# A change to a kernel

A Trainium2 kernel in raw Bass. Each change is traced through the code before it is run; then its result is given, and at the end why.

## The inputs

From the reference program:

~~~python
kernel_name = 'mk_decoder_preln_d1_seqx_r4_38fb36'
~~~

The reference program's inputs, by name, type and shape:

~~~text
x: float32 [8, 256, 256]
ctx_1024: float32 [8, 256, 256]
L0_attn_WA: float32 [256, 256]
L0_attn_WB: float32 [256, 256]
L0_attn_WAf: float32 [256, 256]
L0_attn_WBf: float32 [256, 256]
L0_attn_w1: float32 [1, 256]
L0_attn_w2: float32 [1, 256]
L0_attn_b: float32 [1]
L0_attn_Wc: float32 [1, 256]
L0_xattn_Wq: float32 [256, 256]
L0_xattn_Wk: float32 [256, 256]
L0_xattn_Wv: float32 [256, 256]
L0_ffn_norm_scale: float32 [256]
L0_ffn_w_router: float32 [8, 256]
L0_ffn_w_up: float32 [8, 1408, 256]
L0_ffn_w_down: float32 [8, 256, 704]
~~~

## The kernel

This version passes the check below. Parts that the changes do not touch are left out, as marked.

~~~python
import concourse.bass as bass
from concourse import mybir
from contextlib import ExitStack
P = 128
NBATCH = 8
SEQ = 256
D = 256
NT = NBATCH * SEQ // P
NE = 8
H = 704
HA = 512
HB = H - HA
NH = 6
HLAST = H - (NH - 1) * P
NHS = 2 * NH - 1
UPC = 2 * 2 * H
DNC = NH * D
DNH = DNC // 2
UP_SHIFT = 3 * H
# ... lines 20 to 25 left out
XSCALE = 1024.0
# ... lines 27 to 31 left out
                  (("before", P), ("key", NT * NE), ("restart", P), ("steps", P), ("tileno", 40 * NE),
                   ("column", P), ("starts", NSLOT), ("tokno", 2 * NT), ("padrow", 1))):
# ... lines 34 to 39 left out
def build(nc, x, ctxT, wproj, wproj2, w1, w2, gbias, wq, wk, wv, nscale, wr, wup, wdn, consts, consts_b, consts2, xrow_hbm, out):
    fp32, fp16, bf16, i32 = mybir.dt.float32, mybir.dt.float16, mybir.dt.bfloat16, mybir.dt.int32
    ALU, ACT, AX = mybir.AluOpType, mybir.ActivationFunctionType, mybir.AxisListType
    ds = bass.ds
    (at_const, n_const), (at_const_b, n_const_b), (at_route, n_route) = const_layout()
    ctx = ExitStack()
    with ctx:
# ... lines 47 to 50 left out
        expert_w = sb("expert_w", [P, NE * (UPC + DNC) + DN_SHIFT])
        up_raw = expert_w[:, UP_SHIFT:UP_SHIFT + NE * UPC]
        up_w = expert_w[:, 0:NE * UPC].bitcast(fp16)
        dn_raw = expert_w[:, NE * UPC:NE * (UPC + DNC)]
        dn_w = expert_w[:, NE * UPC + DN_SHIFT:NE * (UPC + DNC) + DN_SHIFT].bitcast(fp16)
        pad_zero = expert_w[:, NE * (UPC + DNC):NE * (UPC + DNC) + D]
        dn_squares = expert_w[:, NE * (UPC + DNC) + DN_SHIFT - DNC // 2:NE * (UPC + DNC) + DN_SHIFT].bitcast(bf16)
        assert UP_SHIFT <= 2 * DNC and D + DNC // 2 <= DN_SHIFT
        rows = sb("rows", [P, NT, D])
# ... lines 60 to 67 left out
        arena = sb("arena", [P, 8104])
# ... lines 69 to 90 left out
        ns_s = view(front, o + 1536, 2)
# ... lines 92 to 104 left out
        mv3 = view(small, 48, 2, 2, 2)
# ... lines 106 to 113 left out
        ve3 = view(small, o, 2, 2, 2)
        r34 = view(small, o + 8, 2, 2, 2)
# ... lines 116 to 122 left out
        up_scale = view(small, o + 4 * NE, 2 * NE)
# ... lines 124 to 131 left out
        squares = view(arena, 4112 + 2 * W1, 2 * H // 2).bitcast(bf16)
# ... lines 133 to 141 left out
        xn = view(arena, 4480, 2, D)
        sk = view(arena, 4992, 2, D)
# ... lines 144 to 146 left out
        assert 5504 + 512 <= o and 4112 + 2 * W1 + H <= 5332 and o + 2048 <= 8104
# ... lines 148 to 176 left out
        sg = view(arena, 1728, H)
        hh = view(arena, 2432, H)
        hT = view(arena, 3136, H).bitcast(fp16).rearrange("p (c n) -> p c n", c=NHS)
        yt = view(arena, 3904, 2, D)
        hs = view(arena, 4416, H).bitcast(fp16)
        hs_high, hs_low_tail, hs_low4, hs_low = hs[:, 0:H], hs[:, H:H + HLAST], hs[:, H + HLAST:H + HLAST + P], hs[:, 2 * H - HA:2 * H]
# ... lines 183 to 188 left out
        s_dnw = [sem(f"down_weights_loaded_{e}") for e in range(NE)]
        s_dn_early = [sem("down_weights_0_loaded_early"), sem("down_weights_1_loaded_early")]
# ... lines 191 to 193 left out
        s_hi, s_lo = sem("weights_high_ready"), sem("weights_low_ready")
# ... lines 195 to 219 left out
        s_st3, s_mv3, s_ve3, s_r34 = sem("sums3_ready"), sem("mean_var3_ready"), sem("var_eps3_ready"), sem("scales3_ready")
        s_pp = sem("pool_step")
        s_s, s_x2s, s_out0 = sem("skip_ready"), sem("x2_plus_skip_ready"), sem("skip_stored")
        s_xh, s_xl, s_xn = sem("xn_high_ready"), sem("xn_low_ready"), sem("xn_ready")
# ... lines 224 to 249 left out
            for s, v in waits:
                eng.wait_ge(s, v)
            nc.vector.tensor_copy(spare[:, 0:1], spare[:, 0:1])
        def live(r, d, n):
            return 0 <= r - d < n
        def steps(eng, step, n, lo, hi):
            for t in range(lo):
                step(t // 2, t % 2, t)
            if hi > lo:
                with eng.Fori(lo // 2, hi // 2) as it:
                    step(it, 0, lo)
# ... lines 261 to 279 stand in the diff
        def dn_part(m, low):
            at_m = m * DNC + (0 if low else DNH)
            return dn_w[:, at_m:at_m + DNH]
        def dn_raw_part(m):
            return dn_raw[:, m * DNH:(m + 1) * DNH]
        def dn_at(w0, c, low):
            at_c = (c // 3) * DNC + (0 if low else DNH) + (c % 3) * D
            return dn_w[:, ds(w0 + at_c, D)]
        @block.sync
        def _(sp):
            def load_x(b):
                sp.dma_start(rows[:, 2 * b:2 * b + 2, :], x[b].rearrange("(j p) n -> p j n", p=P)).then_inc(s_x[b], 16)
            load_x(0)
            sp.dma_start(cst[:, :], consts).then_inc(s_cst, 16)
            for dst, src in ((w1_s, w1.partition_broadcast(P)), (w2_s, w2.partition_broadcast(P)), (wb_s[:, :, 0:D], wproj),
                             (wbf_s[:, :, 0:D], wproj2), (gb_s, gbias.partition_broadcast(P)), (ns_s, nscale)):
                sp.dma_start(dst, src).then_inc(s_fw, 16)
            def load_up(e):
                sp.dma_start(up_raw[:, e * UPC:(e + 1) * UPC], wup[e]).then_inc(s_upw[e], 16)
# ... lines 299 to 304 left out
                load_up(e)
            def load_ctx(b, slot):
                sp.dma_start(cT[:, slot], ctxT[ds(b, 1)].rearrange("o (c p) n -> p (o c) n", p=P)).then_inc(s_c[slot], 16)
            load_ctx(0, 0)
            load_ctx(1, 1)
            for dst, src in ((wk_s, wk), (wq_s, wq), (wv_s, wv), (wr_s, wr)):
                sp.dma_start(dst, src).then_inc(s_fwb, 16)
            sp.dma_start(cst_b[:, :], consts_b).then_inc(s_cstb, 16)
            def load_down(e, place, landed):
                tail = place * DNC + (NH - 1) * D
                sp.dma_start(dn_raw[:, place * DNC:tail], wdn[e][:, 0:(NH - 1) * D]).then_inc(landed, 16)
# ... lines 316 to 331 stand in the diff
                if r == NBATCH:
                    sp.wait_ge(s_V, NBATCH)
                    sp.dma_start(cst2, consts2).then_inc(s_cst2, 16)
                if live(r, 3, NBATCH):
                    b, _, _ = at(it, k, 3)
                    sp.wait_ge(s_xl, b + 1)
                    sp.dma_start(xrow_hbm[ds(b * SEQ, SEQ), 0:D].rearrange("(j p) n -> p j n", p=P),
                                 xrow_f[:, :].rearrange("p (j n) -> p j n", j=2)).then_inc(s_row, 16)
                    sp.wait_ge(s_x2s, b + 1)
                    sp.dma_start(out[ds(b * SEQ, SEQ), :].rearrange("(j p) n -> p j n", p=P), rows[:, ds(b * 2, 2), :]).then_inc(s_out0, 16)
            steps(sp, step_b, B_STEPS[0], B_STEPS[0], B_STEPS[0])
            sp.wait_ge(s_lo, 2 * NE)
            for e in (1, 0):
                load_down(e, e, s_dnw[e])
            sp.wait_ge(s_prob, 1)
            sp.dma_start(xrow_hbm[:, D:XROW].rearrange("(j p) n -> p j n", p=P), ex).then_inc(s_probs, 16)
        @block.scalar
        def _(act):
            act.wait_ge(s_cst, 16)
            nc.scalar.activation(ident16[:, :], ident, ACT.Copy).then_inc(s_sc, 1)
            def square(it, k, r, c):
                if live(r, 2, NE):
                    e = r - 2
                    if c == 0:
# ... lines 356 to 362 stand in the diff
                    act.wait_ge(s_fw, 96)
                if live(r, 1, NBATCH):
                    b, _, slot = at(it, k, 1)
                    act.wait_ge(s_nb1, b + 1)
                    if r >= 3:
                        act.wait_ge(s_P, b - 1)
                        act.wait_ge(s_xu, b - 1)
                        act.wait_ge(s_uw, b - 1)
                    for j in range(2):
                        last = nc.scalar.activation(ut[:, 2 * slot + j, 0:D], rows[:, ds(b * 2 + j, 1), :].squeeze(1), ACT.Identity,
                                                    bias=nb1[:, slot, j:j + 1], scale=rstd1[:, slot, j:j + 1])
                    last.then_inc(s_u, 1)
                square(it, k, r, 0)
                if live(r, 1, NBATCH):
# ... lines 377 to 380 left out
                    nc.scalar.activation(uT[:, 2 * slot:2 * slot + 2, 1:SEQ],
                                         bank[slot][:, :].rearrange("p (c n) -> p c n", c=2)[:, :, 1:SEQ],
                                         ACT.Copy).then_inc(s_uT, 1)
                square(it, k, r, 1)
                if live(r, 2, NBATCH):
                    b, _, slot = at(it, k, 2)
                    act.wait_ge(s_gb, b + 1)
                    act.wait_ge(s_P, b + 1)
                    for j in range(2):
                        last = nc.scalar.activation(gam[:, slot, j:j + 1], bank[2 + 2 * slot + j][:, D:D + 1],
                                                    ACT.Sigmoid, bias=gate_bias[:, slot, j:j + 1])
# ... lines 392 to 404 stand in the diff
                else:
                    place, landed = n, s_dnw[n]
                act.wait_ge(landed, 48)
                if n:
                    act.wait_ge(s_sqd, n)
                nc.scalar.activation(dn_squares, dn_raw[:, place * DNC:(place + 1) * DNC], ACT.Square, scale=1.0 / WSCALE,
                                     accum_out=sqd[:, n:n + 1]).then_inc(s_sqd, 1)
            def down_high(first, last):
                for n in range(first, last):
                    m = 2 * NE - 1 - n
                    if n == 0:
                        act.wait_ge(s_dscl, 2)
                        act.wait_ge(s_pad, 16)
                        act.wait_ge(s_sqd, NE)
                    if m % 2 or n == 0:
                        act.wait_ge(s_dnw[m // 2], 48)
                    if n >= 2:
                        act.wait_ge(s_dlo, n - 1)
                    nc.scalar.activation(dn_part(m, 0), dn_raw_part(m), ACT.Copy,
                                         scale=dn_scale[:, m // 2:m // 2 + 1]).then_inc(s_dhi, 1)
            def xn_high(b):
                if not isinstance(b, int) or b > 0:
# ... lines 427 to 434 stand in the diff
                    if r >= 4:
                        act.wait_ge(s_x2s, b)
                    for j in range(2):
                        last = nc.scalar.activation(sk[:, j], rows[:, ds(b * 2 + j, 1), :].squeeze(1), ACT.Identity,
                                                    bias=nb3[:, slot, j:j + 1], scale=r34[:, slot, 0, j:j + 1])
                    last.then_inc(s_s, 1)
                if live(r, 0, NBATCH):
                    b, _, _ = at(it, k, 0)
                    act.wait_ge(s_nb2, b + 1)
                    if r >= 1:
                        act.wait_ge(s_tr2, b)
                    for j in range(2):
                        last = nc.scalar.activation(u2[:, j], rows[:, ds(b * 2 + j, 1), :].squeeze(1), ACT.Identity,
                                                    bias=nb2[:, ds(b * 2 + j, 1)], scale=rstd2[:, ds(b * 2 + j, 1)])
                    last.then_inc(s_u2, 1)
                if live(r, 1, NBATCH):
# ... lines 451 to 456 left out
                    nc.scalar.activation(vt[:, slot], bank[4][:, :].rearrange("p (c n) -> p c n", c=2),
                                         ACT.Copy).then_inc(s_vt, 1)
                if live(r, 0, NBATCH):
                    b, _, _ = at(it, k, 0)
                    act.wait_ge(s_tr2, b + 1)
                    if r >= 1:
                        act.wait_ge(s_Q, b)
                    nc.scalar.activation(u2T, bank[0][:, :].rearrange("p (c n) -> p c n", c=2),
                                         ACT.Copy).then_inc(s_u2T, 1)
                if r in (2, 3):
# ... lines 467 to 474 stand in the diff
                    nc.scalar.activation(xnT, bank[1][:, :].rearrange("p (c n) -> p c n", c=2),
                                         ACT.Copy).then_inc(s_xnT, 1)
                    if r < NBATCH + 2:
# ... lines 478 to 505 stand in the diff
            def step_e(it, k, r):
                if live(r, 3, NSLOT):
                    i, _, slot = at(it, k, 3)
                    act.wait_ge(s_y, i + 1)
                    act.wait_ge(s_ps, i + 1)
                    if r >= 5:
                        act.wait_ge(s_add, 16 * i - 16)
                    nc.scalar.activation(yt[:, slot], bank[7][:, 0:D], ACT.Copy, scale=pair_scale[:, ds(i, 1)]).then_inc(s_yt, 1)
                if live(r, 1, NSLOT):
                    i, _, slot = at(it, k, 1)
                    e = act.snap(act.value_load(tile_e[0:1, ds(i, 1)], min_val=0, max_val=NE - 1))
# ... lines 517 to 519 left out
                    nc.scalar.activation(sg[:, 0:HA], bank[0][:, 0:HA], ACT.Silu, scale=descale[:, ds(e, 1)]).then_inc(s_sg, 1)
                if live(r, 2, NSLOT):
# ... lines 522 to 525 left out
                    nc.scalar.activation(hT[:, 8:NHS], hT_bank[1], ACT.Copy).then_inc(s_hTb, 1)
                if live(r, 0, NSLOT):
# ... lines 528 to 530 left out
                        act.wait_ge(s_up, 3 * i - 3)
                    nc.scalar.activation(xsT[:, slot], rowsT_bank, ACT.Copy).then_inc(s_xsT, 1)
                if live(r, 1, NSLOT):
                    i, _, slot = at(it, k, 1)
                    act.wait_ge(s_h, 2 * i + 1)
                    if r >= 2:
                        act.wait_ge(s_trh, i)
                    nc.scalar.activation(hs_high[:, 0:HA], hh[:, 0:HA], ACT.Copy).then_inc(s_hhi, 1)
                    act.wait_ge(s_up, 3 * i + 3)
                    if r >= 2:
                        act.wait_ge(s_h, 2 * i)
# ... lines 542 to 549 stand in the diff
            pool.memset(uT[:, :, 0:1], 0.0)
            pool.memset(uT[:, :, SEQ:SEQ + 1], 0.0).then_inc(s_zero, 1)
            pool.memset(pad_zero[:, :], 0.0).then_inc(s_zero, 1)
            pool.wait_ge(s_zero, 2)
            pool.dma_start(out[PADROW:PADROW + P, :], pad_zero[:, :]).then_inc(s_pad, 16)
            pool.wait_ge(s_cst, 16)
            mhalf, minus = const("mhalf"), const("minus")
            def step_a(it, k, r):
                if live(r, 0, NBATCH):
                    b, _, slot = at(it, k, 0)
                    pool.wait_ge(s_ve, b + 1)
                    nc.gpsimd.tensor_tensor(rstd1[:, slot], ve1[:, slot], mhalf[:, 0:2], ALU.pow).then_inc(s_rstd, 1)
                    pool.wait_ge(s_rstd, 2 * b + 1)
                    nc.gpsimd.tensor_tensor(nb1[:, slot], mv1[:, slot, :, 0], rstd1[:, slot], ALU.mult).then_inc(s_rstd, 1)
# ... lines 564 to 566 left out
                    nc.gpsimd.tensor_tensor(nb1[:, slot], nb1[:, slot], minus[:, 0:2], ALU.mult).then_inc(s_nb1, 1)
                if live(r, 1, NBATCH):
# ... lines 569 to 571 left out
                    nc.gpsimd.tensor_tensor(rows[:, ds(b * 2, 2), :], rows[:, ds(b * 2, 2), :], ut[:, 2 * slot:2 * slot + 2, 0:D],
                                            ALU.add).then_inc(s_xu, 1)
                if r >= NBATCH:
# ... lines 575 to 578 left out
                    nc.gpsimd.tensor_tensor(nb2[:, lo:hi], mean2[:, lo:hi], rstd2[:, lo:hi], ALU.mult).then_inc(s_rstd2, 1)
                    pool.wait_ge(s_rstd2, 2 * m + 2)
                    nc.gpsimd.tensor_tensor(nb2[:, lo:hi], nb2[:, lo:hi], minus[:, 0:hi - lo], ALU.mult).then_inc(s_nb2, (hi - lo) // 2)
            steps(pool, step_a, *A_STEPS)
            pool.wait_ge(s_scl, 2)
            nc.gpsimd.tensor_tensor(inv_fro, fro, mhalf[:, 0:NE], ALU.pow).then_inc(s_scl, 1)
            def step_b(it, k, r):
                if r == NBATCH + 1:
                    pool.wait_ge(s_dscl, 1)
                    nc.gpsimd.tensor_tensor(dn_scale, dfro, mhalf[:, 0:NE], ALU.pow).then_inc(s_dscl, 1)
                if live(r, 1, NBATCH):
                    b, _, slot = at(it, k, 1)
                    for n, (bank_read, rotated, dst) in enumerate(((s_rk, s_kr, kr), (s_rq, s_qr, qr))):
                        pool.wait_ge(bank_read, b + 1)
                        if n and r >= 3:
                            pool.wait_ge(s_xn, b - 1)
                        nc.gpsimd.tensor_tensor(dst[:, slot], dst[:, slot], rot[:, n], ALU.add).then_inc(rotated, 1)
                if live(r, 3, NBATCH):
                    b, _, _ = at(it, k, 3)
                    if r > NBATCH:
                        pool.wait_ge(s_xn, r - 2)
                    nc.gpsimd.tensor_tensor(rows[:, ds(b * 2, 2), :], sk, rows[:, ds(b * 2, 2), :], ALU.add).then_inc(s_x2s, 1)
                    pool.wait_ge(s_xh, b + 1)
# ... lines 602 to 608 stand in the diff
                    nc.gpsimd.tensor_tensor(nb3[:, slot], mv3[:, slot, :, 0], r34[:, slot, 0], ALU.mult).then_inc(s_pp, 1)
                    pool.wait_ge(s_pp, 2 * b + 2)
                    nc.gpsimd.tensor_tensor(nb3[:, slot], nb3[:, slot], minus[:, 0:2], ALU.mult).then_inc(s_r34, 1)
            steps(pool, step_b, *B_STEPS)
            pool.wait_ge(s_rd, TILE_LINKS)
            nc.gpsimd.tensor_tensor(marks, in_tile, route("tokno").unsqueeze(2).broadcast_to([P, 2 * NT, NSLOT]),
                                    ALU.mult).then_inc(s_mark, 1)
            pool.wait_ge(s_out0, 16 * NBATCH)
            pool.wait_ge(s_pad, 16)
            pool.wait_ge(s_row, 16 * NBATCH)
            pool.wait_ge(s_probs, 16)
# ... lines 620 to 628 left out
            for i in range(NSLOT):
# ... lines 630 to 632 left out
                pool.indirect_dma_start(out=out, in_=yt[:, i % 2], in_offset=None,
                                        out_offset=bass.IndirectOffsetOnAxis(ap=add_idx[:, i:i + 1], axis=0),
                                        compute_op=ALU.add).then_inc(s_add, 16)
# ... lines 636 to 639 left out
        def _(dve):
# ... lines 641 to 645 left out
            def step_a(it, k, r):
                if live(r, 0, NBATCH):
# ... lines 648 to 650 left out
                    elif r == 4:
                        for later in range(4, NBATCH):
                            dve.wait_ge(s_x[later], 16)
                    for j in range(2):
                        last = V.bn_stats(st6[:, j], rows[:, ds(b * 2 + j, 1), :].squeeze(1))
# ... lines 656 to 661 left out
                    V.tensor_scalar(ve1[:, slot], mv1[:, slot, :, 1], 1e-5, None, ALU.add).then_inc(s_ve, 1)
                if r == 0:
                    dve.wait_ge(s_fw, 96)
                    for n, (w, ww) in enumerate(((wb_s, w1_s), (wbf_s, w2_s))):
                        for c in range(2):
                            last = V.tensor_tensor_reduce(out=bank[6 + n][:, c * D:(c + 1) * D], in0=w[:, c, 0:D], in1=ww,
                                                          scale=1.0, scalar=0.0, op0=ALU.mult, op1=ALU.add, accum_out=w[:, c, D:D + 1])
                    last.then_inc(s_col, 1)
                    dve.wait_ge(s_col, 1)
                    for c in range(2):
                        diagonal = wb_s[:, c, c * P:(c + 1) * P]
                        V.tensor_tensor(diagonal, diagonal, ident, ALU.subtract).then_inc(s_col, 1)
                    for j, (ww, we) in enumerate(((w1_s, w1_edge), (w2_s, w2_edge))):
                        V.tensor_scalar(we, ww, const("edge")[:, j:j + 1], None, ALU.mult).then_inc(s_col, 1)
                if live(r, 3, NBATCH):
# ... lines 677 to 679 left out
                    for j in range(2):
                        last = V.scalar_tensor_tensor(out=rows[:, ds(b * 2 + j, 1), :].squeeze(1),
                                                      in0=bank[2 + 2 * slot + j][:, 0:D], scalar=gam[:, slot, j:j + 1],
                                                      in1=rows[:, ds(b * 2 + j, 1), :].squeeze(1), op0=ALU.mult, op1=ALU.add)
                    last.then_inc(s_x1, 1)
                    wait_apart(dve, (s_x1, b + 1))
                    for j in range(2):
                        last = V.bn_stats(st6[:, 2 + j], rows[:, ds(b * 2 + j, 1), :].squeeze(1))
# ... lines 688 to 693 left out
                    V.tensor_scalar(mean2[:, ds(b * 2, 2)], mv2[:, :, 0], 0.0, None, ALU.add)
                    V.tensor_scalar(ve2[:, ds(b * 2, 2)], mv2[:, :, 1], 1e-5, None, ALU.add).then_inc(s_ve2, 1)
                if live(r, 1, NBATCH):
# ... lines 697 to 702 left out
                    for j, ww in enumerate((w1_edge, w2_edge)):
                        last = V.tensor_tensor_reduce(out=bank[6 + j][:, 0:D], in0=ut[:, 2 * slot + j, 0:D], in1=ww, scale=1.0, scalar=0.0,
                                                      op0=ALU.mult, op1=ALU.add, accum_out=edge_logit[:, slot, j:j + 1])
                    last.then_inc(s_uw, 1)
                    dve.wait_ge(s_uw, b + 1)
                    V.tensor_scalar(gate_bias[:, slot], edge_logit[:, slot], gb_s, None, ALU.add).then_inc(s_gb, 1)
            steps(dve, step_a, *A_STEPS)
            dve.wait_ge(s_fro, 1)
            V.tensor_reduce(fro, bank[1][:, 0:2 * NE].rearrange("p (e c) -> p e c", c=2), AX.X, ALU.add).then_inc(s_scl, 1)
            dve.wait_ge(s_scl, 1)
            V.tensor_scalar(fro, fro, 1e-30, None, ALU.max).then_inc(s_scl, 1)
            dve.wait_ge(s_fwb, 64)
            for c in range(2):
# ... lines 716 to 727 stand in the diff
                    dve.wait_ge(s_dhi, n + 1)
                    if n:
                        dve.wait_ge(s_dlo, n)
                    V.scalar_tensor_tensor(out=dn_part(m, 1), in0=dn_raw_part(m), scalar=dn_scale[:, m // 2:m // 2 + 1],
                                           in1=dn_part(m, 0), op0=ALU.mult, op1=ALU.subtract).then_inc(s_dlo, 1)
            def step_b(it, k, r):
                if r == NBATCH + 1:
                    dve.wait_ge(s_dfro, 1)
                    V.tensor_scalar(dfro, bank[3][:, 0:NE], 1e-37, None, ALU.max).then_inc(s_dscl, 1)
                if live(r, 2, NBATCH):
                    b, _, slot = at(it, k, 2)
# ... lines 739 to 741 left out
                    V.tensor_tensor(retT, bank[5][:, 0:384], const("mask"), ALU.mult).then_inc(s_ret, 1)
                if live(r, 1, NBATCH):
                    b, _, slot = at(it, k, 1)
                    for n, (ready, rotated, read, used, dst, cos, sin) in enumerate((
# ... lines 746 to 753 left out
                        V.tensor_tensor(dst[:, slot], src, cos.unsqueeze(1).broadcast_to([P, 2, SEQ]), ALU.mult)
                        for m in range(2):
                            last = V.tensor_tensor(rot[:, n, m], src[:, 1 - m], sin[:, m * SEQ:(m + 1) * SEQ], ALU.mult)
                        last.then_inc(read, 1)
                if r == 1:
                    dve.wait_ge(s_scl, 3)
                    for c in range(2):
                        last = V.tensor_scalar(up_scale.rearrange("p (e c) -> p e c", c=2)[:, :, c], inv_fro, ns_s[:, c:c + 1], WSCALE,
                                               ALU.mult, ALU.mult)
                    last.then_inc(s_scl, 1)
                    V.tensor_scalar(h_scale, inv_fro, 1.0 / 65536.0, None, ALU.mult)
                    V.tensor_scalar(descale, inv_fro, WSCALE * XSCALE, None, ALU.mult).then_inc(s_scl, 1)
                    dve.wait_ge(s_scl, 5)
# ... lines 767 to 786 stand in the diff
                    V.tensor_tensor(rows[:, ds(b * 2, 2), :], bank[6][:, :].rearrange("p (j n) -> p j n", j=2),
                                    rows[:, ds(b * 2, 2), :], ALU.add).then_inc(s_x2, 1)
                    wait_apart(dve, (s_x2, b + 1))
                    for j in range(2):
                        last = V.bn_stats(st6[:, 2 + j], rows[:, ds(b * 2 + j, 1), :].squeeze(1))
                    last.then_inc(s_st3, 1)
                    wait_apart(dve, (s_st3, b + 1))
                    for j in range(2):
# ... lines 795 to 807 stand in the diff
            done = [0]
            def link(ins):
                done[0] += 1
                ins.then_inc(s_rd, 1)
                dve.wait_ge(s_rd, done[0])
            def wide(v):
                return v.unsqueeze(2).broadcast_to([P, NT, NE])
            dve.wait_ge(s_cst2, 16)
            dve.wait_ge(s_O, NBATCH)
            link(V.tensor_copy(column, route("column")))
            link(V.tensor_copy(starts, route("starts")))
# ... lines 819 to 821 left out
            link(V.tensor_tensor(dsc, sc[:, :, :], wide(m1), ALU.subtract))
            link(V.scalar_tensor_tensor(out=key1, in0=dsc, scalar=0.0, in1=key, op0=ALU.is_ge, op1=ALU.mult))
            link(V.tensor_reduce(km1, key1, AX.X, ALU.max))
            link(V.tensor_tensor(hot[:, 0], key1, wide(km1), ALU.is_equal))
            link(V.scalar_tensor_tensor(out=s2, in0=hot[:, 0], scalar=-1e30, in1=dsc, op0=ALU.mult, op1=ALU.add))
            link(V.tensor_reduce(m2, s2, AX.X, ALU.max))
            link(V.tensor_tensor(key2, s2, wide(m2), ALU.is_equal))
            link(V.tensor_tensor(key2, key2, key, ALU.mult))
            link(V.tensor_reduce(km2, key2, AX.X, ALU.max))
            link(V.tensor_tensor(hot[:, 1], key2, wide(km2), ALU.is_equal))
            both_ej, cum_ej, excl_ej = (v.rearrange("p (e j) -> p j e", e=NE) for v in (both, cum, excl))
            link(V.tensor_tensor(both_ej, hot[:, 0], hot[:, 1], ALU.add))
            link(V.tensor_tensor_scan(cum, route("restart"), both, 0.0, ALU.mult, ALU.add))
            link(V.tensor_tensor(excl, cum, both, ALU.subtract))
            assert done[0] == MARK_LINKS, done[0]
            dve.wait_ge(s_ex, 1)
# ... lines 838 to 844 stand in the diff
                                 route("steps").rearrange("p (e j) -> p e j", e=NE), ALU.is_gt))
            link(V.tensor_reduce(ntile, pick[:, 0:P].rearrange("p (e j) -> p e j", e=NE), AX.X, ALU.add))
            link(V.tensor_tensor_scan(ctile, const("ones")[:, 0:NE], ntile, 0.0, ALU.mult, ALU.add))
            link(V.tensor_tensor(base, ctile, ntile, ALU.subtract))
            link(V.scalar_tensor_tensor(out=pos.rearrange("p (j e) -> p j e", j=NT), in0=base.unsqueeze(1).broadcast_to([P, NT, NE]),
                                        scalar=float(P), in1=bank[0][:, 0:P].rearrange("p (e j) -> p j e", e=NE),
                                        op0=ALU.mult, op1=ALU.add))
            link(V.tensor_tensor(pick.rearrange("p (n a) -> p n a", n=2), hot.rearrange("p n j e -> p n (j e)"),
                                 pos.unsqueeze(1).broadcast_to([P, 2, P]), ALU.mult))
            link(V.tensor_reduce(posf, pick.rearrange("p (n e) -> p n e", e=NE), AX.X, ALU.add))
            link(V.tensor_copy(posi, posf))
            link(V.tensor_scalar(posi, posi, P - 1, None, ALU.bitwise_and))
            link(V.tensor_copy(slot_col, posi))
            link(V.tensor_tensor(slot_tile, posf, slot_col, ALU.subtract))
            link(V.tensor_tensor(in_tile, slot_tile.unsqueeze(2).broadcast_to([P, 2 * NT, NSLOT]),
                                 starts.unsqueeze(1).broadcast_to([P, 2 * NT, NSLOT]), ALU.is_equal))
            assert done[0] == TILE_LINKS, done[0]
            dve.wait_ge(s_xl, NBATCH)
            dve.wait_ge(s_rtr, NBATCH)
            for n in range(4):
# ... lines 865 to 871 stand in the diff
            link(V.tensor_scalar(empty, table, 0.0, route("padrow"), ALU.is_equal, ALU.mult))
            V.scalar_tensor_tensor(out=add_idx[:, :], in0=table, scalar=-1.0, in1=empty,
                                   op0=ALU.add, op1=ALU.add).then_inc(s_take, 1)
            link(V.tensor_tensor(cmpt[0:1].rearrange("p (i e) -> p i e", e=NE),
                                 ctile[0:1].unsqueeze(1).broadcast_to([1, 40, NE]),
                                 route("tileno")[0:1].rearrange("p (i e) -> p i e", e=NE), ALU.is_le))
            link(V.tensor_reduce(tilef[0:1], cmpt[0:1].rearrange("p (i e) -> p i e", e=NE), AX.X, ALU.add))
            V.tensor_scalar(tile_e[:, :], tilef[0:1], float(NE - 1), None, ALU.min).then_inc(s_te, 1)
            dve.wait_ge(s_te, 1)
            V.scalar_tensor_tensor(out=y_scale, in0=inv_fro, scalar=256.0, in1=inv_fro, op0=ALU.mult, op1=ALU.mult).then_inc(s_ysc, 1)
            dve.wait_ge(s_ysc, 1)
            V.tensor_tensor(y_scale, y_scale, dn_scale, ALU.mult).then_inc(s_ysc, 1)
# ... lines 884 to 890 stand in the diff
                    i, _, _ = at(it, k, 2)
                    dve.wait_ge(s_trh, i + 1)
                    if r >= 3:
                        dve.wait_ge(s_y, i)
                    V.tensor_copy(hT[:, 0:8], hT_bank[0]).then_inc(s_hTa, 1)
                if live(r, 0, NSLOT):
                    i, half, slot = at(it, k, 0)
                    e = dve.snap(dve.value_load(tile_e[0:1, ds(i, 1)], min_val=0, max_val=NE - 1))
                    dve.wait_ge(s_xs[slot], 16 * half + 16)
                    V.tensor_tensor(pair_scale[:, ds(i, 1)], xs_row[:, slot, ds(e + D, 1)], y_scale[:, ds(e, 1)],
                                    ALU.mult).then_inc(s_ps, 1)
                if live(r, 1, NSLOT):
                    i, _, _ = at(it, k, 1)
                    e = dve.snap(dve.value_load(tile_e[0:1, ds(i, 1)], min_val=0, max_val=NE - 1))
                    for q, (src, cols) in enumerate(((bank[1][:, 0:HA], slice(0, HA)), (bank[2][:, HB:2 * HB], slice(HA, H)))):
                        dve.wait_ge(s_sg, 2 * i + q + 1)
                        dve.wait_ge(s_up, 3 * i + q + 2)
                        if r >= 2:
                            dve.wait_ge(s_hlo, 2 * i + q - 1)
                        V.scalar_tensor_tensor(out=hh[:, cols], in0=src, scalar=h_scale[:, ds(e, 1)], in1=sg[:, cols],
                                               op0=ALU.mult, op1=ALU.mult).then_inc(s_h, 1)
                        dve.wait_ge(s_hhi, 2 * i + q + 1)
                        if r >= 2 and q == 0:
                            dve.wait_ge(s_trh, i)
                        if q == 0:
                            V.tensor_tensor(hs_low, hh[:, cols], hs_high[:, cols], ALU.subtract).then_inc(s_hlo, 1)
                        else:
# ... lines 918 to 926 stand in the diff
            T = nc.tensor
            def transposes(dst, src):
                for c in range(2):
                    for j in range(2):
                        last = T.transpose(dst[:, c * SEQ + j * P:c * SEQ + (j + 1) * P], src(j, c), ident)
                return last
            pe.wait_ge(s_cst, 16)
            def project(slot, j):
                dst = bank[2 + 2 * slot + j][:, 0:W1]
                for c in range(2):
                    T.matmul(dst, uT[:, 2 * slot + c, j * P:(j + 1) * P], wb_s[:, c], start=c == 0, stop=False)
# ... lines 938 to 983 left out
            def step_b(it, k, r):
# ... lines 985 to 1042 left out
                if live(r, 3, NBATCH):
# ... lines 1044 to 1046 left out
                    pe.wait_ge(s_xn, b + 1)
                    if r >= 4:
                        pe.wait_ge(s_xnT, b)
                    transposes(bank[1], lambda j, c: xn[:, j, c * P:(c + 1) * P]).then_inc(s_tr3, 1)
# ... lines 1051 to 1065 left out
            pe.wait_ge(s_lo, 2 * NE)
# ... lines 1067 to 1069 left out
            def up(i, slot, w0, q, lo, n):
                for m, (c, a, w) in enumerate(products):
                    last = T.matmul(bank[q][:, 0:n], xsT[:, slot, (2 * a + c) * P:(2 * a + c + 1) * P],
                                    up_w[:, ds(w0 + c * UPC + w * 2 * H + lo, n)],
                                    start=m == 0, stop=m == len(products) - 1)
                last.then_inc(s_up, 1)
            def step_e(it, k, r):
                if live(r, 1, NSLOT):
                    i, _, slot = at(it, k, 1)
                    w_up = pe.snap(pe.value_load(tile_e[0:1, ds(i, 1)], min_val=0, max_val=NE - 1) * (2 * UPC))
# ... lines 1080 to 1109 left out
                if live(r, 2, NSLOT):
                    i, _, _ = at(it, k, 2)
                    w_dn = pe.snap(pe.value_load(tile_e[0:1, ds(i, 1)], min_val=0, max_val=NE - 1) * (2 * DNC))
# ... lines 1113 to 1126 left out
def constants():
# ... lines 1128 to 1142 left out
    scale = base[:, None] ** (u[None] / np.float32(512.0))
    freq = np.float32(1.0) / np.float32(10000.0) ** (np.arange(P, dtype=np.float32) / np.float32(P))
    angle = freq[:, None] * u[None]
    for n, s in (("q", scale), ("k", 1 / scale)):
# ... lines 1147 to 1161 left out
def kernel(**inputs):
# ... lines 1163 to 1167 left out
    def chunks(w):
# ... lines 1169 to 1172 left out
    w_down[:, :H] = v["L0_ffn_w_down"].transpose(0, 2, 1)
    cst, cst_b, cst2 = constants()
    value, gate = v["L0_ffn_w_up"][:, :H], v["L0_ffn_w_up"][:, H:]
    w_up = np.concatenate([gate[:, :HA], value[:, :HA], gate[:, HA:], value[:, HA:]], 1)
    arrays = {
        "x": v["x"],
        "ctxT": np.ascontiguousarray(v["ctx_1024"].transpose(0, 2, 1)),
        "wproj": chunks(v["L0_attn_WB"].T),
        "wproj2": chunks(v["L0_attn_WBf"].T),
# ... lines 1182 to 1184 left out
        "wq": chunks(evens_first(v["L0_xattn_Wq"].T)),
        "wk": chunks(evens_first(v["L0_xattn_Wk"].T)),
        "wv": chunks(v["L0_xattn_Wv"].T),
        "nscale": np.ascontiguousarray(v["L0_ffn_norm_scale"].reshape(2, P).T),
        "wr": chunks(v["L0_ffn_w_router"].T),
        "wup": np.ascontiguousarray(w_up.transpose(0, 2, 1).reshape(NE, 2, P, 2 * H)
                                    .transpose(0, 2, 1, 3).reshape(NE, P, UPC)),
# ... lines 1192 to 1203 left out
~~~

## The check

Each version is built for the chip and then run in the instruction-level simulator with its race detector on. The run must end, and the outputs must be finite and agree with the reference within bounds. A version can fail by a data race, a semaphore race, a deadlock, NaN or inf, wrong values, a read of memory that it has not written, or a refusal by the build. The simulator fills memory that was never written with NaN and refuses most reads of bytes that still belong to an earlier tile. The race detector takes semaphore waits and drains, with what follows from them, as order. Queue order serves between TensorE's matmuls and transposes, except in the row-tile case below; on another engine it does not order a compute instruction's write after an earlier compute instruction's read, whatever the distance. It also counts as data races, when nothing orders them, two engines on one PSUM bank and 32-partition quadrant, reads included; two matmuls from different row tiles of one tiling mode into one bank and quadrant; and two Pool instructions in which different Q7 cores both read or both write the same 16 partitions, the cores being counted from each operand's start partition. A wait on an engine's compute instruction covers its earlier compute instructions. Most reads of SBUF or PSUM bytes last written under another tensor's name are refused, padding included.

## Change 1, to the kernel above

~~~diff
--- before.py
+++ after.py
@@ -261,19 +261,19 @@
                     step(it, 1, lo + 1)
             for t in range(hi, n):
                 step(t // 2, t % 2, t)
-        def raw_chunk(e, c):
-            return up_raw[:, ds(e * UPC + c * 2 * H, 2 * H)]
-        def part(e, c, low):
-            return up_w[:, ds(e * 2 * UPC + c * UPC + low * 2 * H, 2 * H)]
+        def raw_chunk(n):
+            return up_raw[:, ds(n * 2 * H, 2 * H)]
+        def part(n, low):
+            return up_w[:, ds(n * UPC + low * 2 * H, 2 * H)]
         def split_chunks(it, k, r):
             if r in (1, 2, 3):
-                return [(r - 1, 0), (r - 1, 1)]
+                return [2 * r - 2, 2 * r - 1]
             if 4 <= r < NBATCH:
-                return [(it + 1, k)]
-            return [(r - 3, 0), (r - 3, 1)] if NBATCH <= r < NBATCH + 3 else []
+                return [it * 3 + 1, it * 3 + 2] if k else [it * 3]
+            return [2 * r - 4, 2 * r - 3] if NBATCH <= r < NBATCH + 2 else []
         MARK_LINKS, TILE_LINKS = 16, 30
-        SQUARES = {2: (0,), 3: (1,), 4: (2,), 5: (3,), 6: (4, 5), 7: (6, 7)}
-        DN_BEFORE, DN_FIRST = 12, 14
+        DN_DRAIN, DN_COUNT, DN_TABLE, DN_GATHER = 4, 7, 9, 15
+        XN_VAR, XN_EPS = (1.0 + 1e-6) / XSCALE ** 2, 1e-5 * 1e-6 / XSCALE ** 2
         A_STEPS = (NBATCH + 3, 4, 8)
         B_STEPS = (NBATCH + 4, 4, 8)
         E_STEPS = (NSLOT + 3, 6, 38)
@@ -316,16 +316,16 @@
                 for lo in (0, HLAST):
                     sp.dma_start(dn_raw[lo:lo + HLAST, tail:tail + D], wdn[e][0:HLAST, (NH - 1) * D:DNC]).then_inc(landed, 16)
             sp.wait_ge(s_pad, 16)
+            for e in range(2):
+                load_down(e, NE - 1 - e, s_dn_early[e])
             def step_b(it, k, r):
                 if 2 <= r < NBATCH:
                     b, _, slot = at(it, k, 0)
                     sp.wait_ge(s_V, b - 1)
                     load_ctx(b, slot)
-                if r < 2:
-                    load_down(r, NE - 1 - r, s_dn_early[r])
-                if 2 <= r < NE - 2:
-                    load_down(r, r, s_dnw[r])
-                if r == NE - 2:
+                if r < NE - 4:
+                    load_down(r + 2, r + 2, s_dnw[r + 2])
+                if r == NE - 4:
                     sp.wait_ge(s_sqd, 2)
                     for e in range(NE - 2, NE):
                         load_down(e, e, s_dnw[e])
@@ -356,7 +356,7 @@
                         act.wait_ge(s_upw[e], 16)
                     if r > 2 or c:
                         act.wait_ge(s_sq, 2 * e + c)
-                    nc.scalar.activation(squares, raw_chunk(e, c), ACT.Square, scale=ns_s[:, c:c + 1],
+                    nc.scalar.activation(squares, raw_chunk(e * 2 + c), ACT.Square, scale=ns_s[:, c:c + 1],
                                          accum_out=sq[:, ds(e * 2 + c, 1)]).then_inc(s_sq, 1)
             def step_a(it, k, r):
                 if r == 2:
@@ -392,13 +392,12 @@
                     last.then_inc(s_gam, 1)
             steps(act, step_a, A_STEPS[0], A_STEPS[0], A_STEPS[0])
             def high_parts(chunks):
-                for e, c in chunks:
-                    if not isinstance(e, int) or e > 0:
-                        act.wait_ge(s_lo, e * 2 + c - 1)
-                    elif c == 0:
+                for n in chunks:
+                    if n >= 2:
+                        act.wait_ge(s_lo, n - 1)
+                    elif n == 0:
                         act.wait_ge(s_scl, 4)
-                    nc.scalar.activation(part(e, c, 0), raw_chunk(e, c), ACT.Copy,
-                                         scale=up_scale[:, ds(e * 2 + c, 1)]).then_inc(s_hi, 1)
+                    nc.scalar.activation(part(n, 0), raw_chunk(n), ACT.Copy, scale=up_scale[:, ds(n, 1)]).then_inc(s_hi, 1)
             def down_square(n):
                 if n < 2:
                     place, landed = NE - 1 - n, s_dn_early[n]
@@ -427,8 +426,10 @@
                     act.wait_ge(s_row, 16 * b)
                 nc.scalar.activation(xrow[:, :, 0:D], xn, ACT.Copy).then_inc(s_xh, 1)
             def step_b(it, k, r):
+                if 4 <= r <= NBATCH + 1:
+                    high_parts(split_chunks(it, k, r))
                 if 4 <= r <= NBATCH:
-                    high_parts(split_chunks(it, k, r))
+                    down_square(r - 1)
                 if live(r, 3, NBATCH):
                     b, _, slot = at(it, k, 3)
                     act.wait_ge(s_r34, b + 1)
@@ -467,8 +468,6 @@
                     high_parts(split_chunks(it, k, r))
                 if live(r, 3, NBATCH):
                     b, _, _ = at(it, k, 3)
-                    if r == NBATCH + 2:
-                        high_parts([(NE - 1, 1)])
                     act.wait_ge(s_tr3, b + 1)
                     if r >= 4:
                         act.wait_ge(s_rtr, b)
@@ -478,28 +477,26 @@
                         xn_high(b)
                 if r == 1:
                     high_parts(split_chunks(it, k, r))
-                for n in SQUARES.get(r, ()):
-                    down_square(n)
-                if r == NBATCH:
-                    high_parts([(NE - 2, 0), (NE - 2, 1)])
-                if r == NBATCH + 1:
-                    high_parts([(NE - 1, 0)])
+                if 1 <= r <= 3:
+                    down_square(r - 1)
                 if live(r, 4, NBATCH):
                     b, _, _ = at(it, k, 4)
                     act.wait_ge(s_rtr, b + 1)
                     nc.scalar.activation(sc[:, ds(b * 2, 2), :],
                                          bank[7][:, 0:2 * NE].rearrange("p (j e) -> p j e", j=2),
                                          ACT.Copy).then_inc(s_sc, 1)
+                    if r == NBATCH + 1:
+                        down_high(0, 2)
                     if r == NBATCH + 2:
-                        down_high(0, 2)
+                        down_high(2, DN_DRAIN)
                     if r == NBATCH + 3:
                         xn_high(b)
             steps(act, step_b, B_STEPS[0], B_STEPS[0], B_STEPS[0])
-            down_high(2, 4)
+            down_high(DN_DRAIN, DN_DRAIN + 1)
             act.wait_ge(s_rd, 4)
             nc.scalar.activation(ex, dsc, ACT.Exp).then_inc(s_ex, 1)
             nc.scalar.activation(spare[:, 1:2], const("mhalf")[:, 0:1], ACT.Silu)
-            down_high(4, DN_BEFORE + 2)
+            down_high(DN_DRAIN + 1, 2 * NE)
             act.wait_ge(s_te, 1)
             act.wait_ge(s_scl, 6)
             act.wait_ge(s_ysc, 4)
@@ -542,8 +539,6 @@
                     nc.scalar.activation(sg[:, HA:H], bank[2][:, 0:HB], ACT.Silu, scale=descale2[:, ds(e, 1)]).then_inc(s_sg, 1)
                     act.wait_ge(s_h, 2 * i + 2)
                     nc.scalar.activation(hs_high[:, HA:H], hh[:, HA:H], ACT.Copy).then_inc(s_hhi, 1)
-                    if r == 1:
-                        down_high(DN_BEFORE + 2, 2 * NE)
             steps(act, step_e, *E_STEPS)
         @block.gpsimd
         def _(pool):
@@ -602,7 +597,7 @@
                     nc.gpsimd.tensor_tensor(xrow[:, :, D:2 * D], xn, xrow[:, :, 0:D], ALU.subtract).then_inc(s_xl, 1)
                 if live(r, 2, NBATCH):
                     b, _, slot = at(it, k, 2)
-                    pool.wait_ge(s_ve3, 4 * b + 4)
+                    pool.wait_ge(s_ve3, b + 1)
                     nc.gpsimd.tensor_tensor(r34[:, slot], ve3[:, slot], mhalf[:, 0:4].rearrange("p (a j) -> p a j", a=2),
                                             ALU.pow).then_inc(s_pp, 1)
                     pool.wait_ge(s_pp, 2 * b + 1)
@@ -716,12 +711,12 @@
                 V.tensor_scalar(wr_s[:, c], wr_s[:, c], ns_s[:, c:c + 1], 1.0 / XSCALE, ALU.mult, ALU.mult).then_inc(s_wr, 1)
             dve.wait_ge(s_cstb, 16)
             def low_parts(chunks):
-                for e, c in chunks:
-                    dve.wait_ge(s_hi, e * 2 + c + 1)
-                    if not isinstance(e, int) or e + c > 0:
-                        dve.wait_ge(s_lo, e * 2 + c)
-                    V.scalar_tensor_tensor(out=part(e, c, 1), in0=raw_chunk(e, c), scalar=up_scale[:, ds(e * 2 + c, 1)],
-                                           in1=part(e, c, 0), op0=ALU.mult, op1=ALU.subtract).then_inc(s_lo, 1)
+                for n in chunks:
+                    dve.wait_ge(s_hi, n + 1)
+                    if not isinstance(n, int) or n > 0:
+                        dve.wait_ge(s_lo, n)
+                    V.scalar_tensor_tensor(out=part(n, 1), in0=raw_chunk(n), scalar=up_scale[:, ds(n, 1)],
+                                           in1=part(n, 0), op0=ALU.mult, op1=ALU.subtract).then_inc(s_lo, 1)
             def down_low(first, last):
                 for n in range(first, last):
                     m = 2 * NE - 1 - n
@@ -767,20 +762,18 @@
                     V.reciprocal(descale, descale).then_inc(s_scl, 1)
                 if live(r, 3, NBATCH):
                     b, _, slot = at(it, k, 3)
-                    dve.wait_ge(s_s, b + 1)
+                    dve.wait_ge(s_pp, 3 * b + 1)
                     if r >= 4:
                         dve.wait_ge(s_tr3, b)
                         dve.wait_ge(s_xl, b)
                     for j in range(2):
-                        last = V.tensor_scalar(xn[:, j], sk[:, j], r34[:, slot, 1, j:j + 1], XSCALE, ALU.mult, ALU.mult)
+                        last = V.tensor_scalar(xn[:, j], rows[:, ds(b * 2 + j, 1), :].squeeze(1), mv3[:, slot, j, 0:1],
+                                               r34[:, slot, 1, j:j + 1], ALU.subtract, ALU.mult)
                     last.then_inc(s_xn, 1)
                 if r == 1 or 4 <= r <= NBATCH:
                     low_parts(split_chunks(it, k, r))
                 if r == NBATCH + 2:
-                    low_parts([(NE - 1, 0), (NE - 1, 1)])
-                    down_low(0, 1)
-                if r == NBATCH + 3:
-                    down_low(1, 2)
+                    down_low(0, DN_DRAIN)
                 if live(r, 2, NBATCH):
                     b, _, slot = at(it, k, 2)
                     dve.wait_ge(s_O, b + 1)
@@ -795,13 +788,8 @@
                         last = V.bn_aggr(mv3[:, slot, j], st6[:, 2 + j])
                     last.then_inc(s_mv3, 1)
                     dve.wait_ge(s_mv3, b + 1)
-                    V.tensor_scalar(ve3[:, slot, 0], mv3[:, slot, :, 1], 1e-5, None, ALU.add).then_inc(s_ve3, 1)
-                    dve.wait_ge(s_ve3, 4 * b + 1)
-                    V.reciprocal(ve3[:, slot, 1], ve3[:, slot, 0]).then_inc(s_ve3, 1)
-                    dve.wait_ge(s_ve3, 4 * b + 2)
-                    V.tensor_tensor(ve3[:, slot, 1], ve3[:, slot, 1], mv3[:, slot, :, 1], ALU.mult).then_inc(s_ve3, 1)
-                    dve.wait_ge(s_ve3, 4 * b + 3)
-                    V.tensor_scalar(ve3[:, slot, 1], ve3[:, slot, 1], 1e-6, None, ALU.add).then_inc(s_ve3, 1)
+                    V.tensor_scalar(ve3[:, slot, 0], mv3[:, slot, :, 1], 1e-5, None, ALU.add)
+                    V.tensor_scalar(ve3[:, slot, 1], mv3[:, slot, :, 1], XN_VAR, XN_EPS, ALU.mult, ALU.add).then_inc(s_ve3, 1)
                 if r in (2, 3, NBATCH + 1):
                     low_parts(split_chunks(it, k, r))
             steps(dve, step_b, *B_STEPS)
@@ -838,7 +826,7 @@
             link(V.tensor_reduce(esum, ex, AX.X, ALU.add))
             link(V.reciprocal(rsum, esum))
             V.tensor_tensor(ex, ex, wide(rsum), ALU.mult).then_inc(s_prob, 1)
-            down_low(2, 4)
+            down_low(DN_DRAIN, DN_COUNT)
             dve.wait_ge(s_cnt, 1)
             link(V.tensor_tensor(pick[:, 0:P].rearrange("p (e j) -> p e j", e=NE),
                                  bank[1][:, 0:NE].unsqueeze(2).broadcast_to([P, NE, NT]),
@@ -865,7 +853,7 @@
                 part_n = slice(8 * n, 8 * n + 8)
                 V.tensor_tensor(in_col[:, part_n], slot_col[:, part_n].unsqueeze(2).broadcast_to([P, 8, P]),
                                 column.unsqueeze(1).broadcast_to([P, 8, P]), ALU.is_equal).then_inc(s_col32, 1)
-            down_low(4, 6)
+            down_low(DN_COUNT, DN_TABLE)
             table = bank[2][:, 0:NSLOT]
             dve.wait_ge(s_tab, 1)
             V.tensor_scalar(take_idx[:, :], table, -1.0, 0.0, ALU.add, ALU.max)
@@ -884,7 +872,7 @@
             dve.wait_ge(s_ysc, 2)
             V.reciprocal(y_scale, y_scale).then_inc(s_ysc, 1)
             V.tensor_copy(descale2, descale).then_inc(s_ysc, 1)
-            down_low(6, DN_BEFORE)
+            down_low(DN_TABLE, DN_GATHER)
             dve.wait_ge(s_ysc, 4)
             def step_e(it, k, r):
                 if live(r, 2, NSLOT):
@@ -918,9 +906,7 @@
                             V.tensor_tensor(hs_low4, hh[:, HA:HA + P], hs_high[:, HA:HA + P], ALU.subtract)
                             V.tensor_tensor(hs_low_tail, hh[:, HA + P:H], hs_high[:, HA + P:H], ALU.subtract).then_inc(s_hlo, 1)
                     if r == 1:
-                        down_low(DN_BEFORE, DN_FIRST)
-                    if r == 2:
-                        down_low(DN_FIRST, 2 * NE)
+                        down_low(DN_GATHER, 2 * NE)
             steps(dve, step_e, *E_STEPS)
         @block.tensor
         def _(pe):
~~~

### Trace

1. Hunks in order.
- `split_chunks`, `raw_chunk`, `part`: flat chunk number n, new schedule; `SQUARES` and `DN_BEFORE` give way to `DN_DRAIN`=4, `DN_COUNT`=7, `DN_TABLE`=9, `DN_GATHER`=15; new `XN_VAR`, `XN_EPS`.
- sync: early down loads before the loop, the others two steps sooner; `s_sqd` wait at r=4.
- scalar: `square` indexing, `high_parts`, one `down_square` per step, `down_high` ranges.
- gpsimd: `s_ve3` wait b+1 in place of 4b+4.
- vector: `low_parts`; `xn` now from `rows`, `mv3`, `r34`, with a wait on `s_pp` replacing `s_s`; `down_low` ranges; `ve3` in two instructions.

2. Does the chunk schedule cover all 16? r=1,2,3 give 0..5. In r=4..7, it=2 gives 6, then 7,8; it=3 gives 9, then 10,11. r=8 gives 12,13 and r=9 gives 14,15. The count of 16 meets `sp.wait_ge(s_lo, 2 * NE)`. `part(n, low)` starts at fp16 element n*UPC, which equals the old e*2*UPC + c*UPC.

3. Is a raw chunk overwritten too soon? In words, raw m is [3H+2Hm, 5H+2Hm), high n is [2Hn, 2Hn+H) and low n is [2Hn+H, 2Hn+2H). High n meets raw n-2, so lows 0..n-2 must be done: `act.wait_ge(s_lo, n - 1)`. Low n meets raw n-1: `dve.wait_ge(s_lo, n)`, with s_hi n+1 covering the scalar reader. Both hold.

4. Can the two engines block over chunks? Scalar r=5 has n=8 waiting for s_lo 7, that is low 6, from vector r=4. Scalar r=7 has n=11 waiting for s_lo 10, low 9, from vector r=6. Scalar r=9 has n=15 waiting for s_lo 14, low 13, from vector r=8, which needs only s_hi 14 from scalar r=8. Each of these scalar waits looks one step back, so no cycle arises here.

5. Squares. `down_square` runs 0,1,2 at r=1..3 and 3..7 at r=4..8, eight in all. Loads: places 7 and 6 before the loop, 2..5 at r=0..3, and 6,7 at r=4 after s_sqd 2, reached at scalar r=2. Square 6 at r=7 and square 7 at r=8 find their loads issued. Three DMAs give the 48. Raw up ends 3H=2112 words into the down area, below place 2 at 3072, so the earlier loads do not touch it.

6. `down_high` gets 0-1, 2-3, 4, 5..15, and `down_low` gets 0-3, 4-6, 7-8, 9-14, 15: all sixteen each. Scalar n=3 at r=10 waits for s_dlo 2, and vector at r=10 issues lows 0 and 1 on s_dhi 1 and 2, available from r=9. Low 3 then needs s_dhi 4, from the same scalar step. This chain by itself can proceed.

7. `ve3`: is one increment enough for two writes? The second instruction increments `s_ve3`, and a wait on it covers the earlier one. The halves are disjoint and both read `mv3` after `dve.wait_ge(s_mv3, b + 1)`. One increment per batch agrees with the gpsimd wait b+1. The algebra also fits: the old scale was XSCALE * rstd * (var/(var+eps)+1e-6)^-1/2, which is ((var(1+1e-6)+1e-5*1e-6)/XSCALE²)^-1/2. Subtracting the mean and then multiplying gives the same `xn`.

8. The new wait is `dve.wait_ge(s_pp, 3 * b + 1)`. What increments `s_pp`? Per batch, gpsimd does:
- `ALU.pow).then_inc(s_pp, 1)`, then `pool.wait_ge(s_pp, 2 * b + 1)`;
- `nb3` multiply `.then_inc(s_pp, 1)`, then `pool.wait_ge(s_pp, 2 * b + 2)`;
- the negation, which increments `s_r34`, not `s_pp`.
So the count rises by two per batch. The engine's own waits 2b+1 and 2b+2 state the same stride, while the vector wait assumes three.

9. By hand. The pow for b=0 is in gpsimd r=2 and leaves s_pp=1; after the multiply it is 2. Batch 1 at r=3 brings 3, 4. Batch 2 at r=4 brings 5, 6. Batch 3 at r=5 would bring 7, 8.
- `xn`(0), vector r=3: wait 1, met.
- `xn`(1), r=4: wait 4, met by batch 1's multiply.
- `xn`(2), r=5 (it=2, k=1): wait 7, which only batch 3's pow supplies.

10. Can gpsimd reach that pow while the vector engine is held? In its r=5, `live(r, 1)` comes first with b=4, and n=1 has `pool.wait_ge(s_xn, b - 1)`, so s_xn ≥ 3. `s_xn` rises once per batch at `last.then_inc(s_xn, 1)`, and only `xn`(0) and `xn`(1) have been issued: it stands at 2. The third increment is `xn`(2), held by s_pp 7. The pow lies later in the gpsimd stream, in `live(r, 2)`. Vector waits on gpsimd and gpsimd on vector, on every schedule. Even without that knot, b=7 would ask for 22, and eight batches give 16.

11. Removing `dve.wait_ge(s_s, b + 1)` raises another question: what orders the scalar write of `sk` before gpsimd's `tensor_tensor(rows..., sk, rows...)`? The printed waits before that add that formerly implied `s_s` for its batch are on `s_xn`. Now `xn` depends on neither `sk` nor its semaphore. For early batches, tensor-engine lines 985 to 1042 are left out and might order the pair through the query path. At r=9, `pool.wait_ge(s_xn, 7)` is the printed guard, and `sk`(6) is written after chunks 14 and 15; no printed wait ties them. That is a race, but at r=9 execution is beyond the stop of step 10.

12. The early `xn` read of `rows` is ordered before gpsimd's rewrite by the `s_xn` waits, and after the x2 write through `s_x2`, `s_st3`, `s_mv3`. Its operands are fp32 SBUF with [P,1] scalars of one dtype, legal for the engine.

13. Weighing: the `s_pp` stride fault is certain and stops batch 2 at r=5. The lost `s_s` order is a real second fault, surely open only in the tail and possibly open earlier behind unseen lines. The forecast is a hang, with a race report as the main alternative.

Verdict before the run: it deadlocks (chance of passing: 2 in 100).

### Result

The version failed with a data race.

~~~text
RaceCondition: Single-core race (core 0)
READ(arena) without proper synchronization with prior op WRITE(arena) which is Activation instruction #75, but this READ is only synchronized with Activation instructions through #73.
Prior Instruction I-336 : ACT Activation wait:S[scales3_ready]>=1 out=[dt.float32@arena_set+4992:[[8104, 128], [1, 256]]] in=[dt.float32@rows_set:[[4096, 128], [1, 256]], dt.float32@small_set+106:[[238, 128], [1, 1]], dt.float32@small_set+158:[[238, 128], [1, 1]], 0] func=ActivationFunctionType.Identity 
Current Instruction I-1153 :  PL TensorTensor out=[dt.float32@rows_set:[[4096, 128], [1, 512]]] in=[dt.float32@arena_set+4992:[[8104, 128], [1, 512]], dt.float32@rows_set:[[4096, 128], [1, 512]]] op=AluOpType.add  update:S[x2_plus_skip_ready]++1
~~~

## Trying a fix

Step 11 found it: I-1153 is gpsimd's add, reading `sk` at arena+4992, and I-336 is batch 0's `sk` write, Activation #75; the reader is ordered only through #73. A gpsimd wait on `s_s` supplies the order. Steps 8 to 10's `s_pp` stride needs mending too.

~~~diff
--- before.py
+++ after.py
@@ -593,4 +593,5 @@
                     if r > NBATCH:
                         pool.wait_ge(s_xn, r - 2)
+                    pool.wait_ge(s_s, b + 1)
                     nc.gpsimd.tensor_tensor(rows[:, ds(b * 2, 2), :], sk, rows[:, ds(b * 2, 2), :], ALU.add).then_inc(s_x2s, 1)
                     pool.wait_ge(s_xh, b + 1)
@@ -763,5 +764,5 @@
                 if live(r, 3, NBATCH):
                     b, _, slot = at(it, k, 3)
-                    dve.wait_ge(s_pp, 3 * b + 1)
+                    dve.wait_ge(s_pp, 2 * b + 1)
                     if r >= 4:
                         dve.wait_ge(s_tr3, b)
~~~

`s_s` rises once per batch after both halves of `sk`, so b + 1 covers them and the scalar reads of `rows`. The scalar step needs only earlier `s_x2s` counts and chunks, so no cycle shows. The `s_pp` wait now names batch b's pow, and the following multiply is ordered after it. The existing `s_xn` waits still guard `rows`. Left-out lines that leaned on the old `s_s` wait remain the main risk. Chance of passing: 85 in 100.

The patched version passed the check.

The run confirms the two waits together; it tested neither alone, and the patched version was not run on a chip. The patch cures the fault and gives up no part of the change: Pool awaited `sk` through `s_xn` before. The forecast's "needs only earlier `s_x2s` counts and chunks" is false. The scalar step also has `act.wait_ge(s_r34, b + 1)`, which Pool meets one step earlier, and from r=4 the waits of `down_square`, whose loads sync issues at least three steps earlier, so there is still no cycle.

## Why change 1 failed

The deciding rule comes from the check, and the Trainium skill's architecture page agrees: engines run independently and only semaphores order them. Vector's wait on `s_s` before it incremented `s_xn` had protected Pool's add. On a chip the add could take stale `sk` values, so the hazard is real there. The `s_pp` rule is that a wait must follow the count's stride per batch, which is two.

The trace in hindsight. Step 11 found the lost edge but left early batches open as possibly ordered by the query path, and step 13 called it "surely open only in the tail and possibly open earlier"; it is open from batch 0. At r=3 Pool's rotations handle batch 2, whose `u2T` scalar writes at r=2, before `sk`(0) at r=3. So that chain likely reaches only earlier scalar work, though it runs through left-out lines. Pool's `pool.wait_ge(s_xn, b - 1)` no longer says anything of `sk`. Tracing r=3 would have put the race two steps before the stop of step 10.

Step 13 then ranked the hang first. The arithmetic of steps 8 to 10 holds, but the race at r=3 ended the run before the hang at r=5 could show.

Step 12 checked only vector's read of `rows`. Scalar's read of them for `sk` lost its order before Pool's rewrite too, likely a further race that the message does not report; the wait on `s_s` in the patched version covers it.

To carry over. When a consumer stops reading a buffer and its wait goes, find every other engine that inherited the producer's completion through that consumer's semaphore, and trace the first trip before ranking the race behind a later hang.
